# A change to a kernel

A Trainium2 kernel in Tile. Each change is traced through the code before it is run; then its result is given, and at the end why.

## The inputs

The reference program's inputs, by name, type and shape:

~~~text
L0_attn_x: float32 [2, 2048, 256]
L0_attn_W_attn: float32 [256, 768]
L0_attn_b_attn: float32 [768]
L0_attn_W_proj: float32 [256, 256]
L0_attn_b_proj: float32 [256]
L0_attn_omega: float32 [16, 128]
L0_ffn_Wg: float32 [4, 256]
L0_ffn_bg: float32 [4]
L0_ffn_Wi: float32 [1024, 256]
L0_ffn_Wo: float32 [256, 1024]
L0_ffn_A: float32 [4, 4, 256]
L0_ffn_B: float32 [4, 1024, 4]
L0_c: float32 [2, 256]
L0_wmod: float32 [256, 1536]
~~~

## The kernel

This version passes the check below.

~~~python
import math
from contextlib import ExitStack
import concourse.bass as bass
import concourse.tile as tile
from concourse import mybir
from concourse.masks import make_identity, make_upper_triangular
from concourse._compat import with_exitstack
FP = mybir.dt.float32
AF = mybir.ActivationFunctionType
ALU = mybir.AluOpType
AX = mybir.AxisListType
P = 128
NH = 16
DH = 16
LN_EPS = 1e-5
DEN_EPS = 1e-6
def keep_written_order(tc):
    before = {}
    order = mybir.DependencyInfo(mybir.DependencyClass.NoSync, mybir.DependencyReason.DATA)
    for ins in list(tc.nc.cur_bb.bb.instructions):
        if ins.engine in before:
            tc.add_manual_dep(ins, before[ins.engine].name, order, reason="written order")
        before[ins.engine] = ins
@with_exitstack
def kernel_body(
    ctx: ExitStack,
    tc: tile.TileContext,
    x: bass.AP,
    w_attn: bass.AP,
    b_attn: bass.AP,
    w_proj: bass.AP,
    b_proj: bass.AP,
    omega: bass.AP,
    wgT: bass.AP,
    bg: bass.AP,
    wiT: bass.AP,
    woT: bass.AP,
    aT: bass.AP,
    bT: bass.AP,
    cT: bass.AP,
    wmod: bass.AP,
    out: bass.AP,
):
    nc = tc.nc
    B, T, C = x.shape
    KC = C // P
    M = omega.shape[1]
    E = wgT.shape[1]
    ER = aT.shape[1]
    R_ = ER // E
    F = wiT.shape[1]
    NF = F // P
    TB = 512
    NT = TB // P
    NBLK = T // TB
    NG = 4
    HG = NH // NG
    HW = 2 * DH
    CH = 8
    COPY2 = 64
    ONE = 2 * ER
    LR = COPY2 + ONE + ER + 2
    W0, RHO = ONE + ER, ONE + ER + 1
    assert M == P and KC == 2 and C == NH * DH and ONE == 32
    const = ctx.enter_context(tc.tile_pool(name="const", bufs=1))
    work = ctx.enter_context(tc.tile_pool(name="work", bufs=2))
    dram = ctx.enter_context(
        tc.tile_pool(name="dram", bufs=2, space=bass.MemoryType.DRAM)
    )
    psum = ctx.enter_context(tc.tile_pool(name="psum", bufs=5, space=bass.MemoryType.PSUM))
    def mm_tile(name):
        return psum.tile([P, TB], FP, tag="mm", name=name)
    N = B * NBLK
    st = {}
    def load(i, pieces=1):
        b, blk = divmod(i, NBLK)
        xt = work.tile([P, NT, C], FP, tag="xt", name=f"xt{i}", bufs=5)
        src = x[b, blk * TB : (blk + 1) * TB, :].rearrange("(t p) c -> p t c", p=P)
        n = NT // pieces
        for t in range(0, NT, n):
            nc.sync.dma_start(xt[:, t : t + n, :], src[:, t : t + n, :])
        st[i] = {"x": xt}
    w_sb = const.tile([P, KC, 3 * C], FP, name="w_sb")
    wi_sb = const.tile([P, KC, F], FP, name="wi_sb")
    wga_sb = const.tile([P, KC, E + ER], FP, name="wga_sb")
    bg_bc = const.tile([P, E], FP, name="bg_bc")
    bqk = const.tile([P, 4], FP, name="bqk")
    bv_bc = const.tile([P, C], FP, name="bv_bc")
    lb_sb = const.tile([LR, F], FP, name="lb_sb")
    om = const.tile([P, M], FP, name="om")
    wp_g = [const.tile([P, KC, C], FP, name=f"wp_g{b}") for b in range(B)]
    wo_g = [const.tile([P, NF, C], FP, name=f"wo_g{b}") for b in range(B)]
    bp_g = [const.tile([P, C], FP, name=f"bp_g{b}") for b in range(B)]
    modT = const.tile([P, 12, B], FP, name="modT")
    scale1 = const.tile([P, 2, KC, B], FP, name="scale1")
    ct_sb = const.tile([P, KC, B], FP, name="ct_sb")
    nc.sync.dma_start(ct_sb, cT.rearrange("(k p) b -> p k b", p=P))
    load(0, NT)
    wm = []
    for n in range(6):
        wm.append(work.tile([P, KC, C], FP, tag="g", name=f"wm{n}", bufs=NF))
    wmv = wmod.rearrange("(k p) n -> p k n", p=P)
    wav = w_attn.rearrange("(k p) n -> p k n", p=P)
    for n in (0, 1):
        nc.scalar.dma_start(wm[n], wmv[:, :, n * C : (n + 1) * C])
    nc.vector.memset(om, -0.5)
    cs = const.tile([P, KC, B], FP, name="cs")
    sig = const.tile([P, KC, B], FP, name="sig")
    nc.scalar.activation(sig, ct_sb, AF.Exp, scale=-1.0)
    nc.vector.tensor_scalar_add(sig, sig, 1.0)
    nc.vector.reciprocal(sig, sig)
    nc.vector.tensor_mul(cs, ct_sb, sig)
    csb = []
    for b in range(B):
        csb.append(work.tile([P, KC, P], FP, tag="r", name=f"csb{b}"))
        nc.vector.tensor_copy(csb[b], cs[:, :, b : b + 1].to_broadcast([P, KC, P]))
    nc.scalar.dma_start(bqk, b_attn[0 : 2 * C].rearrange("(c p) -> p c", p=P))
    for n in (0, 1):
        nc.scalar.dma_start(w_sb[:, :, n * C : (n + 1) * C], wav[:, :, n * C : (n + 1) * C])
    for j in range(HG):
        nc.sync.dma_start(om[2 * DH * j : 2 * DH * j + DH, :], omega)
    nc.sync.dma_start(w_sb[:, :, 2 * C : 3 * C], wav[:, :, 2 * C : 3 * C])
    nc.sync.dma_start(bv_bc, b_attn[2 * C : 3 * C].partition_broadcast(P))
    load(1)
    ident = const.tile([P, P], FP, name="ident")
    make_identity(nc, ident)
    lnm = const.tile([P, 1], FP, name="lnm")
    nc.vector.memset(lnm, -0.5 * math.log(M))
    mhalf = const.tile([P, NT], FP, name="mhalf")
    nc.vector.memset(mhalf, -0.5)
    causal = const.tile([P, P], FP, name="causal")
    make_upper_triangular(nc, causal, val=1.0, diag=True)
    spread = const.tile([LR, P], FP, name="spread")
    for r0, w in ((0, W0), (COPY2, COPY2 + RHO)):
        nc.vector.tensor_copy(
            spread[r0 : r0 + W0 + 2, :],
            ident[r0 : r0 + W0 + 2, w : w + 1].to_broadcast([W0 + 2, P]),
        )
    tie = const.tile([P, E, E], FP, name="tie")
    nc.vector.memset(tie, 0.0)
    for e in range(1, E):
        nc.vector.memset(tie[:, e, 0:e], 1.0)
    def load_more(s):
        if s == 0:
            for n in (3, 4, 2, 5):
                nc.sync.dma_start(wm[n], wmv[:, :, n * C : (n + 1) * C])
        elif s == 1:
            for b in range(B):
                nc.sync.dma_start(wp_g[b], w_proj.rearrange("(k p) n -> p k n", p=P))
                nc.sync.dma_start(bp_g[b], b_proj.partition_broadcast(P))
        elif s == 4:
            nc.sync.dma_start(wga_sb[:, :, 0:E], wgT.rearrange("(k p) n -> p k n", p=P))
            nc.sync.dma_start(wga_sb[:, :, E : E + ER], aT.rearrange("(k p) n -> p k n", p=P))
            nc.sync.dma_start(bg_bc, bg.partition_broadcast(P))
        elif s == 5:
            nc.sync.dma_start(wo_g[0], woT.rearrange("(k p) n -> p k n", p=P))
        elif s == 6:
            for r0 in (0, COPY2):
                for r1 in (0, ER, 2 * ER):
                    nc.sync.dma_start(lb_sb[r0 + r1 : r0 + r1 + ER, :], bT)
        elif s == 8:
            nc.sync.dma_start(wi_sb, wiT.rearrange("(k p) n -> p k n", p=P))
        elif s == 9:
            nc.sync.dma_start(wo_g[1], woT.rearrange("(k p) n -> p k n", p=P))
        elif s == 11:
            for r0 in (0, COPY2):
                nc.vector.tensor_scalar_mul(
                    lb_sb[r0 : r0 + ER, :], lb_sb[r0 : r0 + ER, :], -1.0
                )
    def columns(which):
        pm = mm_tile(f"pm{which}")
        pmv = pm[:, 0 : 4 * B].rearrange("p (n b) -> p n b", b=B)
        for n in range(4):
            for k in range(KC):
                nc.tensor.matmul(
                    pmv[:, n, :],
                    wm[3 * which + n // 2][:, k, (n % 2) * P : (n % 2 + 1) * P],
                    cs[:, k, :],
                    start=(k == 0),
                    stop=(k == KC - 1),
                )
        nc.vector.tensor_copy(modT[:, 6 * which : 6 * which + 4, :], pmv)
        nc.vector.tensor_scalar_add(
            scale1[:, which], modT[:, 6 * which + 2 : 6 * which + 4, :], 1.0
        )
    def gate(b, gi):
        pg = mm_tile(f"pg{b}_{gi}")
        for k in range(KC):
            nc.tensor.matmul(
                pg[:, 0:C], csb[b][:, k, :], wm[2 + 3 * gi][:, k, :],
                start=(k == 0), stop=(k == KC - 1),
            )
        gt2 = work.tile([P, 2, C], FP, tag="rho", name=f"gate{b}_{gi}", bufs=1)
        sgn, row = gt2[:, 0, :], gt2[:, 1, :]
        nc.vector.tensor_scalar(sgn, pg[:, 0:C], 0.0, 2.0, ALU.is_ge, ALU.mult)
        nc.vector.tensor_scalar_add(sgn, sgn, -1.0)
        nc.vector.tensor_mul(row, pg[:, 0:C], sgn)
        nc.vector.scalar_tensor_tensor(row, row, 0.25, sgn, ALU.max, ALU.mult)
        if gi == 0:
            nc.vector.tensor_mul(
                wp_g[b], wp_g[b], row.unsqueeze(1).to_broadcast([P, KC, C])
            )
            nc.vector.tensor_mul(bp_g[b], bp_g[b], row)
        else:
            for f in range(0, NF, 2):
                nc.vector.tensor_mul(
                    wo_g[b][:, f : f + 2, :], wo_g[b][:, f : f + 2, :],
                    row.unsqueeze(1).to_broadcast([P, 2, C]),
                )
    def ln_stats(src, nm):
        stats = work.tile([P, NT, 6], FP, tag="stats", name=f"stats{nm}")
        mv = work.tile([P, NT, 2], FP, tag="mv", name=f"mv{nm}")
        for t in range(NT):
            nc.vector.bn_stats(stats[:, t, :], src[:, t, :])
            nc.vector.bn_aggr(mv[:, t, :], stats[:, t, :])
        rstd = work.tile([P, NT], FP, tag="rstd", name=f"rstd{nm}")
        nc.vector.tensor_scalar_add(rstd, mv[:, :, 1], LN_EPS)
        nc.gpsimd.tensor_tensor(rstd, rstd, mhalf, ALU.pow)
        return mv, rstd
    def ln_apply(src, mv, rstd, nm):
        xh = work.tile([P, NT, C], FP, tag="xh", name=f"xh{nm}", bufs=1)
        for t in range(NT):
            nc.vector.tensor_scalar(
                xh[:, t, :], src[:, t, :], mv[:, t, 0:1], rstd[:, t : t + 1],
                ALU.subtract, ALU.mult,
            )
        return xh
    def to_channels(src, dst, b, which, nm):
        for k in range(KC):
            pt = mm_tile(f"pt{nm}_{k}")
            for t in range(NT):
                nc.tensor.transpose(
                    pt[:, t * P : (t + 1) * P], src[:, t, k * P : (k + 1) * P], ident
                )
            nc.vector.tensor_scalar(
                dst[:, k, :], pt,
                scale1[:, which, k, b : b + 1],
                modT[:, 6 * which + k, b : b + 1],
                ALU.mult, ALU.add,
            )
    def norm1_stats(i):
        st[i]["ln"] = ln_stats(st[i]["x"], f"a{i}")
    def norm1(i):
        s = st[i]
        s["xh"] = ln_apply(s["x"], *s["ln"], f"a{i}")
    def add_bias(i):
        s = st[i]
        nc.gpsimd.tensor_add(
            s["x"], s["x"], bp_g[i // NBLK][:].unsqueeze(1).to_broadcast([P, NT, C])
        )
    def channels1(i):
        s = st[i]
        s["hT"] = work.tile([P, KC, TB], FP, tag="hT", name=f"hT{i}", bufs=1)
        to_channels(s["xh"], s["hT"], i // NBLK, 0, f"a{i}")
        s["feat"], s["qd"] = {}, {}
    def query_key(i, n):
        s = st[i]
        pq = mm_tile(f"pq{i}_{n}")
        for k in range(KC):
            nc.tensor.matmul(
                pq, w_sb[:, k, n * P : (n + 1) * P], s["hT"][:, k, :],
                start=(k == 0), stop=(k == KC - 1),
            )
        qs = work.tile([P, 2, TB], FP, tag="qs", name=f"qs{i}_{n}")
        nc.vector.tensor_scalar(
            qs[:, 0, :], pq, bqk[:, n : n + 1], 1.0 / math.sqrt(DH), ALU.add, ALU.mult
        )
        nc.scalar.activation(qs[:, 1, :], qs[:, 0, :], AF.Square)
        qd = dram.tile([2 * HG, 2, DH, TB], FP, tag="qd", name=f"qd{i}_{n}", bufs=4)
        nc.sync.dma_start(qd[:, 0], qs[:, 0, :])
        if i == 0:
            nc.scalar.dma_start(qd[:, 1], qs[:, 1, :])
        else:
            nc.sync.dma_start(qd[:, 1], qs[:, 1, :])
        s["qd"][n] = qd
    def reload(i, n, hf):
        side, g = divmod(2 * n + hf, NG)
        f = work.tile([P, TB], FP, tag=f"f{side}{g}", name=f"f{i}_{side}{g}", bufs=1)
        nc.sync.dma_start(f, st[i]["qd"][n][hf * HG : (hf + 1) * HG].rearrange("j s d t -> (j s d) t"))
        st[i]["feat"][side, g] = f
    def values(i, t0, t1):
        s = st[i]
        if t0 == 0:
            s["v"] = work.tile([P, NT, NH, HW], FP, tag="v", name=f"v{i}")
            nc.gpsimd.memset(s["v"][:, :, :, DH:HW], 1.0)
        for t in range(t0, t1):
            pv = mm_tile(f"pv{i}_{t}")
            for k in range(KC):
                nc.tensor.matmul(
                    pv[:, 0:C], s["hT"][:, k, t * P : (t + 1) * P], w_sb[:, k, 2 * C : 3 * C],
                    start=(k == 0), stop=(k == KC - 1),
                )
            nc.vector.tensor_add(
                s["v"][:, t, :, 0:DH],
                pv[:, 0:C].rearrange("p (h d) -> p h d", d=DH),
                bv_bc[:].rearrange("p (h d) -> p h d", d=DH),
            )
    S, R, phi, staged, y = {}, {}, {}, {}, {}
    def features(i, g, side):
        f = st[i]["feat"][side, g]
        pps = []
        for j in range(HG):
            pp = mm_tile(f"pp{i}_{g}{j}{side}")
            rs = slice(2 * DH * j, 2 * DH * (j + 1))
            nc.tensor.matmul(
                pp, om[rs, :], f[rs, :], start=True, stop=True, tile_position=(2 * DH * j, 0)
            )
            pps.append(pp)
        return i, g, side, pps
    def exponentials(i, g, side, pps, j0, j1):
        for j in range(j0, j1):
            ph = work.tile(
                [P, TB], FP, tag=f"phi{side}", name=f"phi{i}_{g}{j}{side}", bufs=2 * HG
            )
            nc.scalar.activation(ph, pps[j], AF.Exp, bias=lnm)
            phi[i, g, side, j] = ph
    def carried(i, t):
        return (i % NBLK, t) != (NBLK - 1, NT - 1)
    def scores(i, g, t):
        ts = slice(t * P, (t + 1) * P)
        q, k = ([phi[i, g, side, j] for j in range(HG)] for side in range(2))
        pa = psum.tile([P, TB], FP, tag="at", name=f"pa{i}_{g}{t}", bufs=2)
        for j in range(HG):
            nc.tensor.matmul(
                pa[:, j * P : (j + 1) * P], k[j][:, ts], q[j][:, ts], start=True, stop=True
            )
        am = work.tile([P, HG, P], FP, tag="am", name=f"am{i}_{g}{t}")
        nc.vector.tensor_mul(
            am, pa[:].rearrange("p (h q) -> p h q", h=HG),
            causal[:].unsqueeze(1).to_broadcast([P, HG, P]),
        )
        kt = None
        if carried(i, t):
            pk = psum.tile([P, TB], FP, tag="at", name=f"pk{i}_{g}{t}", bufs=2)
            for j in range(HG):
                nc.tensor.transpose(pk[:, j * P : (j + 1) * P], k[j][:, ts], ident)
            kt = work.tile([P, HG, M], FP, tag="kt", name=f"kt{i}_{g}{t}")
            if t % 2 == 0:
                nc.scalar.copy(kt[:].rearrange("p h m -> p (h m)"), pk)
            else:
                nc.vector.tensor_copy(kt[:].rearrange("p h m -> p (h m)"), pk)
        staged[i, g, t] = (am, kt)
    def state_and_outputs(i, g, t):
        ts = slice(t * P, (t + 1) * P)
        am, kt = staged.pop((i, g, t))
        fresh = i % NBLK == 0 and t == 0
        bank = psum.tile([P, TB], FP, tag="s", name=f"ps{i}_{g}{t}", bufs=1)
        ps, py, pt = (bank[:, n * P : (n + 1) * P] for n in range(3))
        vs = [st[i]["v"][:, t, g * HG + j, :] for j in range(HG)]
        rows = [slice(j * HW, (j + 1) * HW) for j in range(HG)]
        if kt is not None:
            for j in range(HG):
                nc.tensor.matmul(ps[rows[j], :], vs[j], kt[:, j, :], start=True, stop=True)
        for j in range(HG):
            nc.tensor.matmul(py[rows[j], :], vs[j], am[:, j, :], start=True, stop=fresh)
        if not fresh:
            for j in range(HG):
                nc.tensor.matmul(
                    py[rows[j], :], S[g][:, rows[j]], phi[i, g, 0, j][:, ts],
                    start=False, stop=True,
                )
        if kt is not None:
            new = work.tile([P, M], FP, tag=f"R{g}", name=f"R{i}_{g}{t}")
            if fresh:
                nc.vector.tensor_copy(new, ps)
            else:
                nc.vector.tensor_add(new, ps, R[g])
            R[g] = new
        if t == 0:
            y[g] = work.tile([P, TB], FP, tag="y", name=f"y{i}_{g}")
        nc.vector.tensor_copy(y[g][:, ts], py)
        if t == NT - 1:
            if g == 0:
                st[i]["ydr"] = dram.tile([NG, HG, 2, DH, TB], FP, tag="ydr", name=f"ydr{i}")
            nc.sync.dma_start(st[i]["ydr"][g].rearrange("j s d t -> (j s d) t"), y[g])
        return pt
    def state(i, g, t, pt):
        if not carried(i, t):
            return
        nc.tensor.transpose(pt, R[g], ident)
        new = work.tile([P, P], FP, tag=f"S{g}", name=f"S{i}_{g}{t}")
        nc.scalar.copy(new, pt)
        S[g] = new
    def divide_load(i):
        s = st[i]
        den = work.tile([P, TB // CH], FP, tag="den", name=f"den{i}")
        nc.sync.dma_start(
            den, s["ydr"][:, :, 1, 0, :].rearrange("g j (c t) -> (g j) c t", c=CH)
        )
        num = work.tile([P, KC, TB], FP, tag="num", name=f"num{i}", bufs=1)
        for k in range(KC):
            nc.sync.dma_start(
                num[:, k, :],
                s["ydr"][2 * k : 2 * k + 2, :, 0].rearrange("g j d t -> (g j) d t"),
            )
        s["den"], s["yT"] = den, num
    def divide_invert(i):
        s = st[i]
        den = s["den"]
        nc.vector.tensor_scalar_add(den, den, DEN_EPS)
        nc.vector.reciprocal(den, den)
        rdr = dram.tile([NH, TB], FP, tag="rdr", name=f"rdr{i}")
        nc.sync.dma_start(rdr[:].rearrange("h (c t) -> (h c) t", c=CH), den)
        inv = work.tile([P, KC, TB], FP, tag="inv", name=f"inv{i}", bufs=1)
        for k in range(KC):
            nc.sync.dma_start(
                inv[:, k, :],
                rdr[k * 8 : (k + 1) * 8, :].unsqueeze(1).to_broadcast([8, DH, TB]),
            )
        s["inv"] = inv
    def divide(i):
        s = st[i]
        for k in range(KC):
            nc.vector.tensor_mul(s["yT"][:, k, :], s["yT"][:, k, :], s["inv"][:, k, :])
    def project(i, t0, t1):
        s = st[i]
        for t in range(t0, t1):
            po = mm_tile(f"po{i}_{t}")
            for k in range(KC):
                nc.tensor.matmul(
                    po[:, 0:C], s["yT"][:, k, t * P : (t + 1) * P], wp_g[i // NBLK][:, k, :],
                    start=(k == 0), stop=(k == KC - 1),
                )
            nc.vector.tensor_add(s["x"][:, t, :], po[:, 0:C], s["x"][:, t, :])
    def norm2_stats(i):
        st[i]["ln"] = ln_stats(st[i]["x"], f"f{i}")
    def norm2(i):
        st[i]["xh"] = ln_apply(st[i]["x"], *st[i]["ln"], f"f{i}")
    def channels2(i):
        h2 = work.tile([P, KC, TB], FP, tag="h2", name=f"h2_{i}", bufs=1)
        to_channels(st[i]["xh"], h2, i // NBLK, 1, f"f{i}")
        st[i]["h2"] = h2
    def router(i):
        s = st[i]
        pr = mm_tile(f"pr{i}")
        prv = pr[:, 0 : NT * (E + ER)].rearrange("p (t n) -> p t n", n=E + ER)
        for t in range(NT):
            for k in range(KC):
                nc.tensor.matmul(
                    prv[:, t, :], s["h2"][:, k, t * P : (t + 1) * P], wga_sb[:, k, :],
                    start=(k == 0), stop=(k == KC - 1),
                )
        lo = work.tile([P, NT, E, R_], FP, tag="lo", name=f"lo{i}")
        nc.vector.tensor_copy(
            lo[:].rearrange("p t e r -> p t (e r)"), prv[:, :, E : E + ER]
        )
        sc = work.tile([P, NT, E], FP, tag="sc", name=f"sc{i}")
        nc.vector.tensor_add(
            sc, prv[:, :, 0:E], bg_bc[:].unsqueeze(1).to_broadcast([P, NT, E])
        )
        red = work.tile([P, NT, 1], FP, tag="red", name=f"red{i}")
        nc.vector.tensor_reduce(red, sc, AX.X, ALU.max)
        nc.vector.tensor_tensor(sc, sc, red[:].to_broadcast([P, NT, E]), ALU.subtract)
        nc.scalar.activation(sc, sc, AF.Exp)
        s["lo"], s["sc"] = lo, sc
    def choose(i):
        s = st[i]
        lo, sc = s["lo"], s["sc"]
        los = work.tile([P, NT, LR], FP, tag="los", name=f"los{i}")
        nc.gpsimd.memset(los, 0.0)
        tot = work.tile([P, NT, 1], FP, tag="tot", name=f"tot{i}")
        nc.vector.tensor_reduce(tot, sc, AX.X, ALU.add)
        nc.vector.reciprocal(tot, tot)
        nc.vector.tensor_mul(sc, sc, tot[:].to_broadcast([P, NT, E]))
        other = sc[:].unsqueeze(2).to_broadcast([P, NT, E, E])
        own = sc[:].unsqueeze(3).to_broadcast([P, NT, E, E])
        gt = work.tile([P, NT, E, E], FP, tag="gt", name=f"gt{i}")
        eq = work.tile([P, NT, E, E], FP, tag="eq", name=f"eq{i}")
        nc.vector.tensor_tensor(gt, other, own, ALU.is_gt)
        nc.vector.tensor_tensor(eq, other, own, ALU.is_equal)
        nc.vector.tensor_mul(eq, eq, tie[:].unsqueeze(1).to_broadcast([P, NT, E, E]))
        nc.vector.tensor_add(gt, gt, eq)
        rank = work.tile([P, NT, E], FP, tag="rank", name=f"rank{i}")
        nc.vector.tensor_reduce(rank, gt, AX.X, ALU.add)
        sel = work.tile([P, 2, NT, E], FP, tag="sel", name=f"sel{i}")
        for sl in range(2):
            nc.vector.scalar_tensor_tensor(
                sel[:, sl], rank, float(sl), sc, ALU.is_equal, ALU.mult
            )
        wt = work.tile([P, 2, NT, 1], FP, tag="wt", name=f"wt{i}")
        nc.vector.tensor_reduce(wt[:, :, :, 0], sel, AX.X, ALU.add)
        is2 = work.tile([P, NT, E], FP, tag="is2", name=f"is2{i}")
        nc.vector.tensor_scalar(is2, rank, 1.0, None, ALU.is_equal)
        nc.vector.tensor_mul(sel[:, 1], is2, wt[:, 0].to_broadcast([P, NT, E]))
        for r0, sl in ((0, 0), (ER, 1), (ONE, 0)):
            nc.vector.tensor_mul(
                los[:, :, r0 : r0 + ER].rearrange("p t (e r) -> p t e r", r=R_),
                lo, sel[:, sl].unsqueeze(3).to_broadcast([P, NT, E, R_]),
            )
        nc.vector.tensor_copy(los[:, :, W0 : W0 + 1], wt[:, 0])
        inv = work.tile([P, NT, 1], FP, tag="iw", name=f"iw{i}")
        nc.vector.reciprocal(inv, wt[:, 0])
        nc.vector.tensor_mul(los[:, :, RHO : RHO + 1], wt[:, 1], inv)
        nc.vector.tensor_copy(los[:, :, COPY2:LR], los[:, :, 0 : LR - COPY2])
        s["los"] = los
    def low_rank(i):
        s = st[i]
        pl = mm_tile(f"pl{i}")
        for t in range(NT):
            nc.tensor.transpose(pl[0:LR, t * P : (t + 1) * P], s["los"][:, t, :], ident)
        lT = work.tile([LR, TB], FP, tag="lT", name=f"lT{i}", bufs=1)
        nc.scalar.copy(lT, pl[0:LR, :])
        s["lT"] = lT
    def weigh(i):
        s = st[i]
        pw = []
        for sl in range(2):
            pw.append(mm_tile(f"pw{i}_{sl}"))
            rs = slice(COPY2 * sl + ONE, COPY2 * sl + W0 + 2)
            nc.tensor.matmul(
                pw[sl], spread[rs, :], s["lT"][rs, :],
                start=True, stop=True, tile_position=(COPY2 * sl + ONE, 0),
            )
        for k in range(KC):
            nc.vector.tensor_mul(s["h2"][:, k, :], s["h2"][:, k, :], pw[0])
        rho = work.tile([P, TB], FP, tag="rho", name=f"rho{i}", bufs=1)
        nc.scalar.copy(rho, pw[1])
        s["rho"], s["g"], s["pair"] = rho, [], {}
    def hidden(i, n):
        s = st[i]
        pair = []
        for f in (2 * n, 2 * n + 1):
            ph = mm_tile(f"ph{i}_{f}")
            for k in range(KC):
                nc.tensor.matmul(
                    ph, wi_sb[:, k, f * P : (f + 1) * P], s["h2"][:, k, :],
                    start=(k == 0), stop=False, skip_group_check=True,
                )
            pair.append([f, ph, COPY2 * (f % 2), None])
        for f, ph, r0, _ in pair:
            rs = slice(r0 + ONE, r0 + ONE + ER)
            nc.tensor.matmul(
                ph, lb_sb[rs, f * P : (f + 1) * P], s["lT"][rs, :],
                start=False, stop=True, skip_group_check=True, tile_position=(r0 + ONE, 0),
            )
        for e in pair:
            e[3] = work.tile([P, TB], FP, tag="r", name=f"r{i}_{e[0]}")
            nc.scalar.activation(e[3], e[1], AF.Relu)
        s["pair"][n] = pair
    def second(i, n):
        s = st[i]
        pair = s["pair"].pop(n)
        for f, ph, r0, _ in pair:
            rs = slice(r0, r0 + ONE)
            nc.tensor.matmul(
                ph, lb_sb[rs, f * P : (f + 1) * P], s["lT"][rs, :],
                start=False, stop=True, skip_group_check=True, tile_position=(r0, 0),
            )
        for f, ph, _, r in pair:
            g = work.tile([P, TB], FP, tag="g", name=f"g{i}_{f}", bufs=NF)
            nc.vector.scalar_tensor_tensor(g, ph, 0.0, s["rho"], ALU.max, ALU.mult)
            nc.gpsimd.tensor_add(g, g, r)
            s["g"].append(g)
    def finish(i, t):
        s = st[i]
        po = mm_tile(f"pf{i}_{t}")
        for f in range(NF):
            nc.tensor.matmul(
                po[:, 0:C], s["g"][f][:, t * P : (t + 1) * P], wo_g[i // NBLK][:, f, :],
                start=(f == 0), stop=(f == NF - 1),
            )
        nc.vector.tensor_add(s["x"][:, t, :], po[:, 0:C], s["x"][:, t, :])
    def store(i):
        b, blk = divmod(i, NBLK)
        nc.sync.dma_start(
            out[b, blk * TB : (blk + 1) * TB, :].rearrange("(t p) c -> p t c", p=P),
            st.pop(i)["x"],
        )
    def finish_last(i):
        b, blk = divmod(i, NBLK)
        s = st.pop(i)
        banks = [mm_tile(f"pf{i}_{n}") for n in range(NT)]
        for f0, f1 in ((0, NF - 2), (NF - 2, NF)):
            for t in range(NT):
                po = banks[t][:, 0:C]
                for f in range(f0, f1):
                    nc.tensor.matmul(
                        po, s["g"][f][:, t * P : (t + 1) * P], wo_g[b][:, f, :],
                        start=(f == 0), stop=(f == NF - 1), skip_group_check=True,
                    )
                if f1 == NF:
                    nc.vector.tensor_add(s["x"][:, t, :], po, s["x"][:, t, :])
                    r0 = blk * TB + t * P
                    nc.sync.dma_start(out[b, r0 : r0 + P, :], s["x"][:, t, :])
    norm1_stats(0)
    columns(0)
    norm1(0)
    channels1(0)
    query_key(0, 0)
    query_key(0, 2)
    for n, hf in ((0, 0), (2, 0), (0, 1), (2, 1)):
        reload(0, n, hf)
    values(0, 0, NT)
    query_key(0, 1)
    query_key(0, 3)
    for n, hf in ((1, 0), (3, 0), (1, 1), (3, 1)):
        reload(0, n, hf)
    norm1_stats(1)
    norm1(1)
    channels1(1)
    for side in range(2):
        exponentials(*features(0, 0, side), 0, HG)
    scores(0, 0, 0)
    STEPS = NG * NT
    def before(i, s):
        a, p, q = i + 1, i - 1, i - 2
        if a < N:
            if s in (0, 2, 12, 14):
                query_key(a, {0: 0, 2: 2, 12: 1, 14: 3}[s])
            elif s in (1, 3, 13, 15):
                for hf in range(2):
                    reload(a, {1: 0, 3: 2, 13: 1, 15: 3}[s], hf)
            elif s == 4:
                values(a, 0, 2)
            elif s == 8:
                values(a, 2, 4)
        if a + 1 < N and s == 15:
            channels1(a + 1)
        if i == 0:
            if s in (5, 7):
                gate((s - 5) // 2, 0)
            elif s == 9:
                columns(1)
        if i == 1 and s in (3, 5):
            gate((s - 3) // 2, 1)
        if 0 <= q:
            if s in (1, 3, 5):
                hidden(q, (s + 1) // 2)
            elif s in (7, 9, 11, 13):
                finish(q, (s - 7) // 2)
                if s == 13:
                    store(q)
        if 0 <= p < N:
            if s == 6:
                project(p, 0, NT)
            elif s == 8:
                channels2(p)
            elif s == 10:
                router(p)
            elif s == 13:
                low_rank(p)
            elif s == 14:
                weigh(p)
            elif s == 15:
                hidden(p, 0)
    def behind(i, s):
        p, q = i - 1, i - 2
        if 0 <= q and s in (1, 3, 5):
            second(q, (s + 1) // 2)
        if 0 <= p < N:
            if s == 1:
                divide_invert(p)
            elif s == 4:
                divide(p)
            elif s == 6:
                norm2_stats(p)
            elif s == 7:
                norm2(p)
            elif s == 10:
                choose(p)
            elif s == 15:
                second(p, 0)
        if i + 2 < N:
            if s == 3:
                load(i + 2)
            elif s == 10:
                norm1_stats(i + 2)
            elif s == 13:
                norm1(i + 2)
        if i + 1 < N and s == 14:
            if i == 0:
                add_bias(0)
            add_bias(i + 1)
        if i < N and s == STEPS - 1:
            divide_load(i)
        if i == 0:
            load_more(s)
    for i in range(N):
        for s in range(STEPS):
            before(i, s)
            g, t = divmod(s, NT)
            ni, ns = (i, s + 1) if s + 1 < STEPS else (i + 1, 0)
            pt = state_and_outputs(i, g, t)
            if t % 2 == 0:
                gi, gg = (i, g + 1) if g + 1 < NG else (i + 1, 0)
                if gi < N:
                    quad = features(gi, gg, t // 2)
                    exponentials(*quad, 0, 2)
            if ni < N:
                scores(ni, *divmod(ns, NT))
            state(i, g, t, pt)
            if t % 2 == 0 and gi < N:
                exponentials(*quad, 2, HG)
            behind(i, s)
    p, q = N - 1, N - 2
    hidden(q, 1)
    divide_invert(p)
    hidden(q, 2)
    second(q, 1)
    hidden(q, 3)
    second(q, 2)
    divide(p)
    project(p, 0, NT)
    second(q, 3)
    norm2_stats(p)
    norm2(p)
    finish(q, 0)
    channels2(p)
    finish(q, 1)
    router(p)
    choose(p)
    finish(q, 2)
    finish(q, 3)
    store(q)
    low_rank(p)
    weigh(p)
    for n in range(NF // 2):
        hidden(p, n)
        if n:
            second(p, n - 1)
    second(p, NF // 2 - 1)
    finish_last(p)
    keep_written_order(tc)
def kernel(**inputs):
    import numpy as _np
    import concourse.bacc as _bacc
    import concourse.tile as _tile
    from concourse import mybir as _mybir
    from concourse.bass_utils import run_bass_kernel_spmd as _run
    a = {k: _np.asarray(v) for k, v in inputs.items()}
    lora_a, lora_b = a["L0_ffn_A"], a["L0_ffn_B"]
    laid = {
        "x": a["L0_attn_x"],
        "w_attn": a["L0_attn_W_attn"],
        "b_attn": a["L0_attn_b_attn"],
        "w_proj": a["L0_attn_W_proj"],
        "b_proj": a["L0_attn_b_proj"],
        "omega": a["L0_attn_omega"],
        "wgT": a["L0_ffn_Wg"].T,
        "bg": a["L0_ffn_bg"],
        "wiT": a["L0_ffn_Wi"].T,
        "woT": a["L0_ffn_Wo"].T,
        "aT": lora_a.reshape(-1, lora_a.shape[-1]).T,
        "bT": lora_b.transpose(0, 2, 1).reshape(-1, lora_b.shape[1]),
        "cT": a["L0_c"].T,
        "wmod": a["L0_wmod"],
    }
    nc = _bacc.Bacc("TRN2", target_bir_lowering=False, num_devices=1)
    arrays, args = {}, []
    for name, v in laid.items():
        v = _np.ascontiguousarray(v)
        arrays[f"in_{name}_dram"] = v
        args.append(
            nc.dram_tensor(
                f"in_{name}_dram", v.shape, _mybir.dt.from_np(v.dtype), kind="ExternalInput"
            ).ap()
        )
    shape = a["L0_attn_x"].shape
    args.append(
        nc.dram_tensor("out_0_dram", shape, _mybir.dt.float32, kind="ExternalOutput").ap()
    )
    with _tile.TileContext(nc) as tc:
        kernel_body(tc, *args)
    r = _run(nc, [arrays], core_ids=[0])
    return r.results[0]["out_0_dram"]
~~~

## The check

Each version is built for the chip and then run in the instruction-level simulator with its race detector on. The run must end, and the outputs must be finite and agree with the reference within bounds. A version can fail by a data race, a semaphore race, a deadlock, NaN or inf, wrong values, a read of memory that it has not written, or a refusal by the build. The simulator fills memory that was never written with NaN and refuses most reads of bytes that still belong to an earlier tile. Tile gives a tile its slot at its first write; tiles of one tag take their slots in the order in which the code first writes them, while other ready work may be reordered; a deadlock over slots is found when the kernel is built.

## Change 1, to the kernel above

~~~diff
--- before.py
+++ after.py
@@ -57,6 +57,7 @@
     HG = NH // NG
     HW = 2 * DH
     CH = 8
+    CG = P // 4
     COPY2 = 64
     ONE = 2 * ER
     LR = COPY2 + ONE + ER + 2
@@ -128,8 +129,16 @@
     nc.vector.memset(lnm, -0.5 * math.log(M))
     mhalf = const.tile([P, NT], FP, name="mhalf")
     nc.vector.memset(mhalf, -0.5)
-    causal = const.tile([P, P], FP, name="causal")
-    make_upper_triangular(nc, causal, val=1.0, diag=True)
+    tri = work.tile([P, P], FP, tag="am", name="tri")
+    make_upper_triangular(nc, tri, val=1.0, diag=True)
+    causal = const.tile([P, HG, P], FP, name="causal")
+    for c in range(4):
+        for j in range(HG):
+            nc.vector.tensor_copy(
+                causal[c * CG : (c + 1) * CG, j, :], tri[(c ^ j) * CG : ((c ^ j) + 1) * CG, :]
+            )
+    pa = psum.tile([P, TB], FP, tag="pa", name="pa", bufs=1)
+    nc.vector.memset(pa, 0.0)
     spread = const.tile([LR, P], FP, name="spread")
     for r0, w in ((0, W0), (COPY2, COPY2 + RHO)):
         nc.vector.tensor_copy(
@@ -202,11 +211,14 @@
             )
             nc.vector.tensor_mul(bp_g[b], bp_g[b], row)
         else:
-            for f in range(0, NF, 2):
-                nc.vector.tensor_mul(
-                    wo_g[b][:, f : f + 2, :], wo_g[b][:, f : f + 2, :],
-                    row.unsqueeze(1).to_broadcast([P, 2, C]),
-                )
+            rows_g[b] = row
+    rows_g = {}
+    def gate_wo(b, f0, f1):
+        for f in range(f0, f1, 2):
+            nc.vector.tensor_mul(
+                wo_g[b][:, f : f + 2, :], wo_g[b][:, f : f + 2, :],
+                rows_g[b].unsqueeze(1).to_broadcast([P, 2, C]),
+            )
     def ln_stats(src, nm):
         stats = work.tile([P, NT, 6], FP, tag="stats", name=f"stats{nm}")
         mv = work.tile([P, NT, 2], FP, tag="mv", name=f"mv{nm}")
@@ -261,7 +273,10 @@
                 pq, w_sb[:, k, n * P : (n + 1) * P], s["hT"][:, k, :],
                 start=(k == 0), stop=(k == KC - 1),
             )
-        qs = work.tile([P, 2, TB], FP, tag="qs", name=f"qs{i}_{n}")
+        tag = {1: "inv", 3: "h2"}.get(n, "qs") if i == 0 else "qs"
+        qs = work.tile(
+            [P, 2, TB], FP, tag=tag, name=f"qs{i}_{n}", bufs=2 if tag == "qs" else 1
+        )
         nc.vector.tensor_scalar(
             qs[:, 0, :], pq, bqk[:, n : n + 1], 1.0 / math.sqrt(DH), ALU.add, ALU.mult
         )
@@ -278,24 +293,28 @@
         f = work.tile([P, TB], FP, tag=f"f{side}{g}", name=f"f{i}_{side}{g}", bufs=1)
         nc.sync.dma_start(f, st[i]["qd"][n][hf * HG : (hf + 1) * HG].rearrange("j s d t -> (j s d) t"))
         st[i]["feat"][side, g] = f
-    def values(i, t0, t1):
-        s = st[i]
-        if t0 == 0:
+    def values(i, t):
+        s = st[i]
+        if t == 0:
             s["v"] = work.tile([P, NT, NH, HW], FP, tag="v", name=f"v{i}")
             nc.gpsimd.memset(s["v"][:, :, :, DH:HW], 1.0)
-        for t in range(t0, t1):
-            pv = mm_tile(f"pv{i}_{t}")
+        pv = mm_tile(f"pv{i}_{t}")
+        wv = w_sb[:, :, 2 * C : 3 * C].rearrange("p k (g j d) -> p k j g d", j=HG, d=DH)
+        for j in range(HG):
             for k in range(KC):
-                nc.tensor.matmul(
-                    pv[:, 0:C], s["hT"][:, k, t * P : (t + 1) * P], w_sb[:, k, 2 * C : 3 * C],
-                    start=(k == 0), stop=(k == KC - 1),
-                )
-            nc.vector.tensor_add(
-                s["v"][:, t, :, 0:DH],
-                pv[:, 0:C].rearrange("p (h d) -> p h d", d=DH),
-                bv_bc[:].rearrange("p (h d) -> p h d", d=DH),
-            )
-    S, R, phi, staged, y = {}, {}, {}, {}, {}
+                for c in range(4):
+                    t0 = t * P + (c ^ j) * CG
+                    nc.tensor.matmul(
+                        pv[c * CG : (c + 1) * CG, j * HG * DH : (j + 1) * HG * DH],
+                        s["hT"][:, k, t0 : t0 + CG], wv[:, k, j],
+                        start=(k == 0), stop=(k == KC - 1),
+                    )
+        nc.vector.tensor_add(
+            s["v"][:, t, :, 0:DH].rearrange("p (g j) d -> p j g d", j=HG),
+            pv[:, 0:C].rearrange("p (j g d) -> p j g d", j=HG, d=DH),
+            bv_bc[:].rearrange("p (g j d) -> p j g d", j=HG, d=DH),
+        )
+    S, R, phi, staged, y, due = {}, {}, {}, {}, {}, []
     def features(i, g, side):
         f = st[i]["feat"][side, g]
         pps = []
@@ -307,40 +326,45 @@
             )
             pps.append(pp)
         return i, g, side, pps
-    def exponentials(i, g, side, pps, j0, j1):
-        for j in range(j0, j1):
+    def quarters(ap, j):
+        n, b = {1: (2, CG), 2: (2, 2 * CG), 3: (4, CG)}[j]
+        return ap.rearrange("p (a n b) -> p a n b", n=n, b=b)
+    def exponentials(i, g, side, pps):
+        for j in range(HG):
             ph = work.tile(
                 [P, TB], FP, tag=f"phi{side}", name=f"phi{i}_{g}{j}{side}", bufs=2 * HG
             )
-            nc.scalar.activation(ph, pps[j], AF.Exp, bias=lnm)
+            if side and j:
+                nc.scalar.activation(
+                    quarters(ph[:], j)[:, :, ::-1], quarters(pps[j][:], j), AF.Exp, bias=lnm
+                )
+            else:
+                nc.scalar.activation(ph, pps[j], AF.Exp, bias=lnm)
             phi[i, g, side, j] = ph
     def carried(i, t):
         return (i % NBLK, t) != (NBLK - 1, NT - 1)
     def scores(i, g, t):
+        q, k = ([phi[i, g, side, j] for j in range(HG)] for side in range(2))
         ts = slice(t * P, (t + 1) * P)
-        q, k = ([phi[i, g, side, j] for j in range(HG)] for side in range(2))
-        pa = psum.tile([P, TB], FP, tag="at", name=f"pa{i}_{g}{t}", bufs=2)
-        for j in range(HG):
-            nc.tensor.matmul(
-                pa[:, j * P : (j + 1) * P], k[j][:, ts], q[j][:, ts], start=True, stop=True
-            )
+        for u in range(4):
+            for c in range(4):
+                j, t0 = c ^ u, t * P + c * CG
+                nc.tensor.matmul(
+                    pa[c * CG : (c + 1) * CG, j * P + u * CG : (j + 1) * P],
+                    k[j][:, t0 : t0 + CG], q[j][:, t * P + u * CG : (t + 1) * P],
+                    start=True, stop=True,
+                )
         am = work.tile([P, HG, P], FP, tag="am", name=f"am{i}_{g}{t}")
-        nc.vector.tensor_mul(
-            am, pa[:].rearrange("p (h q) -> p h q", h=HG),
-            causal[:].unsqueeze(1).to_broadcast([P, HG, P]),
-        )
+        nc.vector.tensor_mul(am, pa[:].rearrange("p (h q) -> p h q", h=HG), causal)
         kt = None
         if carried(i, t):
-            pk = psum.tile([P, TB], FP, tag="at", name=f"pk{i}_{g}{t}", bufs=2)
+            pk = psum.tile([P, TB], FP, tag="pk", name=f"pk{i}_{g}{t}", bufs=1)
             for j in range(HG):
                 nc.tensor.transpose(pk[:, j * P : (j + 1) * P], k[j][:, ts], ident)
             kt = work.tile([P, HG, M], FP, tag="kt", name=f"kt{i}_{g}{t}")
-            if t % 2 == 0:
-                nc.scalar.copy(kt[:].rearrange("p h m -> p (h m)"), pk)
-            else:
-                nc.vector.tensor_copy(kt[:].rearrange("p h m -> p (h m)"), pk)
+            nc.scalar.copy(kt[:].rearrange("p h m -> p (h m)"), pk)
         staged[i, g, t] = (am, kt)
-    def state_and_outputs(i, g, t):
+    def outputs(i, g, t):
         ts = slice(t * P, (t + 1) * P)
         am, kt = staged.pop((i, g, t))
         fresh = i % NBLK == 0 and t == 0
@@ -366,6 +390,7 @@
             else:
                 nc.vector.tensor_add(new, ps, R[g])
             R[g] = new
+            due.append((i, g, t, pt))
         if t == 0:
             y[g] = work.tile([P, TB], FP, tag="y", name=f"y{i}_{g}")
         nc.vector.tensor_copy(y[g][:, ts], py)
@@ -373,14 +398,13 @@
             if g == 0:
                 st[i]["ydr"] = dram.tile([NG, HG, 2, DH, TB], FP, tag="ydr", name=f"ydr{i}")
             nc.sync.dma_start(st[i]["ydr"][g].rearrange("j s d t -> (j s d) t"), y[g])
-        return pt
-    def state(i, g, t, pt):
-        if not carried(i, t):
-            return
-        nc.tensor.transpose(pt, R[g], ident)
-        new = work.tile([P, P], FP, tag=f"S{g}", name=f"S{i}_{g}{t}")
-        nc.scalar.copy(new, pt)
-        S[g] = new
+    def state():
+        for i, g, t, pt in due:
+            nc.tensor.transpose(pt, R[g], ident)
+            new = work.tile([P, P], FP, tag=f"S{g}", name=f"S{i}_{g}{t}")
+            nc.scalar.copy(new, pt)
+            S[g] = new
+        due.clear()
     def divide_load(i):
         s = st[i]
         den = work.tile([P, TB // CH], FP, tag="den", name=f"den{i}")
@@ -436,10 +460,13 @@
         prv = pr[:, 0 : NT * (E + ER)].rearrange("p (t n) -> p t n", n=E + ER)
         for t in range(NT):
             for k in range(KC):
-                nc.tensor.matmul(
-                    prv[:, t, :], s["h2"][:, k, t * P : (t + 1) * P], wga_sb[:, k, :],
-                    start=(k == 0), stop=(k == KC - 1),
-                )
+                for c in range(4):
+                    t0 = t * P + c * CG
+                    nc.tensor.matmul(
+                        prv[c * CG : (c + 1) * CG, t, :],
+                        s["h2"][:, k, t0 : t0 + CG], wga_sb[:, k, :],
+                        start=(k == 0), stop=(k == KC - 1),
+                    )
         lo = work.tile([P, NT, E, R_], FP, tag="lo", name=f"lo{i}")
         nc.vector.tensor_copy(
             lo[:].rearrange("p t e r -> p t (e r)"), prv[:, :, E : E + ER]
@@ -586,112 +613,126 @@
     columns(0)
     norm1(0)
     channels1(0)
+    query_key(0, 2)
     query_key(0, 0)
-    query_key(0, 2)
-    for n, hf in ((0, 0), (2, 0), (0, 1), (2, 1)):
+    for n, hf in ((2, 0), (0, 0), (2, 1), (0, 1)):
         reload(0, n, hf)
-    values(0, 0, NT)
+    query_key(0, 3)
     query_key(0, 1)
-    query_key(0, 3)
-    for n, hf in ((1, 0), (3, 0), (1, 1), (3, 1)):
+    for n, hf in ((3, 0), (1, 0), (3, 1), (1, 1)):
         reload(0, n, hf)
+    for t in range(NT):
+        values(0, t)
     norm1_stats(1)
     norm1(1)
-    channels1(1)
-    for side in range(2):
-        exponentials(*features(0, 0, side), 0, HG)
+    for g, side in ((0, 1), (0, 0)):
+        exponentials(*features(0, g, side))
     scores(0, 0, 0)
-    STEPS = NG * NT
-    def before(i, s):
+    exponentials(*features(0, 1, 1))
+    PAIRS = NG * NT // 2
+    def run_full(i, k):
         a, p, q = i + 1, i - 1, i - 2
+        if 0 <= q:
+            if k < 3:
+                hidden(q, k + 1)
+            elif k < 7:
+                if k == 3:
+                    project(p, 0, NT)
+                    norm2_stats(p)
+                elif k == 4:
+                    channels2(p)
+                finish(q, k - 3)
+                if k == 6:
+                    store(q)
+        elif 0 <= p:
+            if k == 3:
+                project(p, 0, NT)
+                norm2_stats(p)
+            elif k == 4:
+                channels2(p)
+        if 0 <= p < N:
+            if k == 6:
+                low_rank(p)
+            elif k == 7:
+                weigh(p)
+                hidden(p, 0)
         if a < N:
-            if s in (0, 2, 12, 14):
-                query_key(a, {0: 0, 2: 2, 12: 1, 14: 3}[s])
-            elif s in (1, 3, 13, 15):
-                for hf in range(2):
-                    reload(a, {1: 0, 3: 2, 13: 1, 15: 3}[s], hf)
-            elif s == 4:
-                values(a, 0, 2)
-            elif s == 8:
-                values(a, 2, 4)
-        if a + 1 < N and s == 15:
-            channels1(a + 1)
+            if k == 0:
+                channels1(a)
+            elif k in (1, 2, 5, 7):
+                query_key(a, {1: 2, 2: 0, 5: 3, 7: 1}[k])
         if i == 0:
-            if s in (5, 7):
-                gate((s - 5) // 2, 0)
-            elif s == 9:
+            if k in (2, 3):
+                gate(k - 2, 0)
+            elif k == 4:
                 columns(1)
-        if i == 1 and s in (3, 5):
-            gate((s - 3) // 2, 1)
-        if 0 <= q:
-            if s in (1, 3, 5):
-                hidden(q, (s + 1) // 2)
-            elif s in (7, 9, 11, 13):
-                finish(q, (s - 7) // 2)
-                if s == 13:
-                    store(q)
+        if 0 <= q and k < 3:
+            second(q, k + 1)
+        if 0 <= p and k == 7:
+            second(p, 0)
+    def amid(i, k):
+        a, p = i + 1, i - 1
         if 0 <= p < N:
-            if s == 6:
-                project(p, 0, NT)
-            elif s == 8:
-                channels2(p)
-            elif s == 10:
-                router(p)
-            elif s == 13:
-                low_rank(p)
-            elif s == 14:
-                weigh(p)
-            elif s == 15:
-                hidden(p, 0)
-    def behind(i, s):
-        p, q = i - 1, i - 2
-        if 0 <= q and s in (1, 3, 5):
-            second(q, (s + 1) // 2)
-        if 0 <= p < N:
-            if s == 1:
+            if k == 0:
                 divide_invert(p)
-            elif s == 4:
+            elif k == 2:
                 divide(p)
-            elif s == 6:
-                norm2_stats(p)
-            elif s == 7:
+            elif k == 3:
                 norm2(p)
-            elif s == 10:
-                choose(p)
-            elif s == 15:
-                second(p, 0)
+        if a < N:
+            for kk, n, hf in ((2, 2, 0), (2, 2, 1), (3, 0, 0), (3, 0, 1), (6, 3, 0), (6, 3, 1), (7, 1, 0), (7, 1, 1)):
+                if kk == k:
+                    reload(a, n, hf)
+        if i == 1:
+            if 1 <= k <= 6:
+                gate_wo((k - 1) // 3, *((0, 4), (4, 6), (6, 8))[(k - 1) % 3])
+            if k in (0, 3):
+                gate(k // 3, 1)
+    def behind(i, k):
+        a, p = i + 1, i - 1
+        if 0 <= p < N and k == 5:
+            choose(p)
         if i + 2 < N:
-            if s == 3:
+            if k == 1:
                 load(i + 2)
-            elif s == 10:
+            elif k == 6:
                 norm1_stats(i + 2)
-            elif s == 13:
+            elif k == 7:
                 norm1(i + 2)
-        if i + 1 < N and s == 14:
+        if a < N and k == 6:
             if i == 0:
                 add_bias(0)
-            add_bias(i + 1)
-        if i < N and s == STEPS - 1:
+            add_bias(a)
+        if i < N and k == PAIRS - 1:
             divide_load(i)
-        if i == 0:
-            load_more(s)
+    def chunk_at(n):
+        i, n = divmod(n, NG * NT)
+        return i, *divmod(n, NT)
+    TOTAL = N * NG * NT
     for i in range(N):
-        for s in range(STEPS):
-            before(i, s)
-            g, t = divmod(s, NT)
-            ni, ns = (i, s + 1) if s + 1 < STEPS else (i + 1, 0)
-            pt = state_and_outputs(i, g, t)
-            if t % 2 == 0:
-                gi, gg = (i, g + 1) if g + 1 < NG else (i + 1, 0)
-                if gi < N:
-                    quad = features(gi, gg, t // 2)
-                    exponentials(*quad, 0, 2)
-            if ni < N:
-                scores(ni, *divmod(ns, NT))
-            state(i, g, t, pt)
-            if t % 2 == 0 and gi < N:
-                exponentials(*quad, 2, HG)
-            behind(i, s)
+        for k in range(PAIRS):
+            n = (i * PAIRS + k) * 2
+            run_full(i, k)
+            state()
+            scores(*chunk_at(n + 1))
+            if k == 5 and i:
+                router(i - 1)
+            outputs(*chunk_at(n))
+            gi, gg = divmod(n // NT + 1 + k % 2, NG)
+            quad = features(gi, gg, k % 2) if gi < N else None
+            amid(i, k)
+            state()
+            if quad:
+                exponentials(*quad)
+            if 3 <= k < 7 and i + 1 < N:
+                values(i + 1, k - 3)
+            if n + 2 < TOTAL:
+                scores(*chunk_at(n + 2))
+            outputs(*chunk_at(n + 1))
+            if i == 0:
+                load_more(2 * k)
+                load_more(2 * k + 1)
+            behind(i, k)
     p, q = N - 1, N - 2
     hidden(q, 1)
     divide_invert(p)
~~~

### Trace

1. Hunks in order.
- `CG = 32`.
- `tri` (tag `am`); `causal` becomes [P,4,128]; one PSUM tile `pa` (bufs 1), zeroed.
- `gate(b,1)` keeps `row` (tag `rho`, bufs 1); `gate_wo` applies it later.
- `qs0_1` takes tag `inv`, `qs0_3` tag `h2`.
- `values` per chunk, 32-column matmuls, token quarters permuted by `c ^ j`.
- `exponentials` permutes key quarters.
- `scores` writes parts of `pa`; `pk` gets its own tag.
- `state` is deferred through `due`.
- `router` uses 32-column matmuls.
- New prologue and schedule.

2. Space. PSUM: `mm` 5 + `pa` 1 + `pk` 1 + `s` 1 = 8 banks, equal to the earlier 5+2+1. SBUF grows by 1536 B per partition (`causal` 512 to 2048). `qs` is 4096 B, the size of `inv` and `h2`. The full total needs E, ER and F; `gate_wo` implies NF = 8.

3. Is the permutation consistent? `quarters` with n reversed: j=1 (n=2, b=32) swaps neighbours, c^1; j=2 (n=2, b=64) gives c^2; j=3 (n=4) maps c to 3−c = c^3. So column quarter c of `k[j]` holds token quarter c^j. `values` puts `t0 = t*P + (c ^ j)*CG` on partition quarter c for head g·4+j, and `causal[c, j]` copies `tri` quarter c^j. `kt` rows follow `k[j]`, matching `vs[j]`. All four agree.

4. `scores`: j = c^u, so u = c^j is the true key quarter; queries run from `u*CG` to 128 (widths 128, 96, 64, 32). The skipped columns precede the key quarter, hold the memset's 0.0, are never rewritten, and meet mask 0. The Trainium skill, "PSUM — Partial Sum Buffer", states that a first matmul clears bits, not data, over bank × written quadrants. Every matmul here has `start=True, stop=True`, so nothing accumulates wrongly.

5. `values` and `router` groups. For j=0: k=0 starts quadrants 0..3, k=1 adds to each, and j=1 starts only afterwards, on columns 64..127. One open group per quadrant, all with K=128 from partition 0, hence one row tile. Output starts 0/32/64/96 are legal column positions. The `causal` copies have one SBUF input each. `wv[:, k, j]` is a 4×16 strided moving operand, 64 columns as the output.

6. Bank `s`, bufs 1. Order per pair: `state()` (chunk n−1), `outputs(n)`, `state()` (n), `outputs(n+1)`. Each `pt` is written and copied before the next bank's first write, and `S[g]` is fresh before the next `outputs`. The last chunk is carried for g<3 only by `carried`, which tests t=3 of the last block for every g, so `due` is empty at the end.

7. Features timing. `gi, gg = divmod(n//4 + 1 + k%2, 4)`, side k%2. For i=0: k=0 gives (g1, q); k=1 (g2, k); k=2 (g2, q); k=3 (g3, k); k=4 (g3, q); k=5 (block 1, g0, k); k=6 (1, g0, q); k=7 (1, g1, k); next block k=0 (1, g1, q). `scores(n+2)` first needs g1 at k=1, with both sides made. Reloads of block 1: n=2 (`f10`, `f11`) at k=2, n=0 at k=3, n=3 (`f12`, `f13`) at k=6, n=1 (`f02`, `f03`) at k=7. Their old readers ran at k≤−1, k≤0, k≤3, k≤4: all earlier. New readers come at k=5, 6, 7 and later.

8. `phi1` slots, bufs 8, two groups live. At k=1, `exponentials` writes g2's keys while g0's and g1's exist. g0's last key reader is `scores(n+1)` = chunk 3, written earlier in k=1; `scores(n+2)` reads g1. The slots free. For `phi0` at k=2: g0's queries were last read by `outputs(3)` in k=1. No cycle.

9. `am`, `kt`, bufs 2: `scores(n+1)` with n staged makes two; `outputs(n)` frees one before `scores(n+2)`. `tri` is released after the `causal` copies.

10. Tag `mm`, 5 slots. `features` holds 4 until `exponentials`; `amid` lies between. At i=1, k∈{0,3}, `gate` takes the fifth, read by VectorE at once, then needs the `rho` slot. At k=0 no `rho{i}` exists (`weigh(0)` comes at k=7), and `gate1_0` finished in block 0. At k=3 `gate_wo(0,6,8)` precedes `gate(1,1)`, releasing batch 0's row; `gate_wo(1,…)` runs at k=4,5,6, before `rho0` at k=7. In `run_full`, k=7: `pw` 2 + `ph` 2 + `pq` 1 = 5, with `second` closing the pair. Fits.

11. Tag `g`, 8 slots: six `wm` tiles, the last read by `gate(1,1)` at i=1, k=3; `g` tiles begin at k=7. Tag `r`: `csb[1]` is last read there too, before `hidden(0,0)`.

12. Writers before readers in block 0. `load_more(0), (1)` follow k=0: `wm[2..5]`, `wp_g`, `bp_g`; `gate(0,0)` at k=2, `gate(1,0)` at k=3, `columns(1)` at k=4, `add_bias` at k=6. `load_more(5)` fills `wo_g[0]` at k=2, (9) `wo_g[1]` at k=4, (6) `lb_sb` at k=3, (11) scales it at k=5. All precede use. `finish(0,0)` at i=2 follows all `gate_wo`.

13. Tag `xh`, bufs 1. Prologue: `norm1(1)` writes after `channels1(0)`; `channels1(1)` reads at i=0, k=0. `norm1(i+2)` at k=7 is read by `channels1` at the next k=0; `norm2(p)` at k=3 is read by `channels2` at k=4. `st["ln"]`: `norm1_stats` at k=6 and `norm1` at k=7 pair up; `mv`, `rstd` alternate within 2 slots. `hT`, bufs 1: last readers `values` (k=6) and `query_key` (k=7), before the next `channels1`.

14. Tag `h2`, bufs 1: `hidden(q,3)` at k=2 is the last reader, `channels2(p)` writes at k=4. `lT`: `second(q,3)` at k=2, `low_rank(p)` at k=6 after `router`/`choose` at k=5. `divide_invert` k=0, `divide` k=2, `project` k=3: ordered. `num` is rewritten at k=7, after `project`.

15. Tag `v`, bufs 2: `values(i+1,0)` at k=3 reuses block i−1's slot, long read. `scores`/`outputs` of block i+1 start at k=7 and after, past `values(i+1,3)` at k=6. `xt`, bufs 5: `load(i+2)` at k=1 has i−2..i+2 live, five; `store(i−3)` came in the previous block. `add_bias(a)` at k=6 follows `norm1(a)`. `qd`, bufs 4: each block's four are reloaded within the block.

16. Removed `tensor_copy` of `pk` leaves ScalarE as its one reader; `pa` and `pk` are separate tiles, so separate banks. The negative-step ScalarE output steps only an outer free dim, −32 or −64 elements, inside the row; the Trainium skill does not say whether ScalarE is barred from that, and the verdict does not rest on it.

17. Forecast. No slot cycle, unwritten read or index mismatch was found. The riskiest new access is the VectorE read of all of `pa`, including columns no matmul writes; `nc.vector.memset(pa, 0.0)` on the single persistent tile closes it. Residual risks are a build refusal over the extra 1536 B or the reversed output pattern. The version is expected to pass.

Verdict before the run: it passes the check (chance of passing: 77 in 100).

### Result

The version passed the check.

## Why change 1 passed

A near version deadlocked:

~~~text
DeadlockException: Deadlock detected!
Tile am1_10_2115 (needed by I-2116, InstTensorTensor from kernel.py::349) is waiting for a slot of tag 'am' of pool 'work' (bufs=2); all of that tag's slots are held by gate0_1_1928, gate1_1_2079.
If the tiles on a line above must be live at the same time, raise bufs= for their tag or give some of them another tag.
  line 801, in kernel: with _tile.TileContext(nc) as tc:
~~~

From that version to this one (the hunks that bear on the fault; 5 others are left out):

~~~diff
--- before.py
+++ after.py
@@ -200,5 +200,5 @@
                 start=(k == 0), stop=(k == KC - 1),
             )
-        gt2 = work.tile([P, 2, C], FP, tag="am" if gi else "rho", name=f"gate{b}_{gi}", bufs=2 if gi else 1)
+        gt2 = work.tile([P, 2, C], FP, tag="rho", name=f"gate{b}_{gi}", bufs=1)
         sgn, row = gt2[:, 0, :], gt2[:, 1, :]
         nc.vector.tensor_scalar(sgn, pg[:, 0:C], 0.0, 2.0, ALU.is_ge, ALU.mult)
@@ -683,8 +685,8 @@
                     reload(a, n, hf)
         if i == 1:
-            if k in (0, 1):
-                gate(k, 1)
             if 1 <= k <= 6:
-                gate_wo((k - 1) // 3, *((0, 2), (2, 4), (4, 8))[(k - 1) % 3])
+                gate_wo((k - 1) // 3, *((0, 4), (4, 6), (6, 8))[(k - 1) % 3])
+            if k in (0, 3):
+                gate(k // 3, 1)
     def behind(i, k):
         a, p = i + 1, i - 1
~~~

The tightest place is the lifetime of the output-gate row. `gate(b, 1)` now stores `rows_g[b] = row`, and `gate_wo` reads it over three later pairs, so the tile holds its slot across the attention loop. The rule is Tile's, named by the message: a tag has `bufs` slots, and a tile waits when earlier tiles hold them all.

This version keeps the row on `tag="rho"`, `bufs=1`, and writes `gate_wo(...)` ahead of `gate(k // 3, 1)` in `amid`. Batch 0's row is written at k=0 and read at k=1, 2, 3; at k=3 the last read `(6, 8)` precedes `gate(1, 1)`. Batch 1's row is read at k=4, 5, 6, before `weigh(0)` writes `rho0` at k=7. The attention tag `am` is left to `tri` in the prologue and to `scores`.

The near version used `tag="am" if gi else "rho"` with two slots and ran `gate(k, 1)` at k=0 and 1. After `amid` at k=1, `gate0_1_1928` (read until k=3) and `gate1_1_2079` (read until k=6) held both `am` slots. The same pair's `scores(n + 2)`, chunk (1, 1, 0), needs `am1_10_2115`, and its VectorE multiply I-2116 is written before the reads that would free a slot; `keep_written_order` keeps that order. The build found the cycle, so no program resulted. Either half of the change alone: not run.

The trace in hindsight. Step 10 decided it: `gate_wo(0,6,8)` before `gate(1,1)` at k=3, and batch 1's row finished before `rho0`. Step 9 covered the `am` slots.

Step 6, "The last chunk is carried for g<3 only by `carried`", is false: `carried` ignores g and is false at t=3 of a last block for all four groups; the conclusion that `due` ends empty holds.

Step 10, "read by VectorE at once, then needs the `rho` slot", has the order wrong: the first VectorE read of `pg` writes `sgn` in `gt2`, so it needs the `rho` slot first; that slot is free at k=0 and k=3, so the conclusion holds.

Step 2 left out the full total, which needs E, ER and F. The result settles the SBUF fit and the build's acceptance of the reversed ScalarE output pattern; on the chip: not run.

To carry over. When a change keeps a pool tile alive across loop trips, as `rows_g` does, list its first write and last read in written order and count the live tiles of its tag against `bufs` at every later allocation of that tag.
